# A change to a kernel

A Trainium2 kernel in raw Bass. Each change is traced through the code before it is run; then its result is given, and at the end why.

## The inputs

From the reference program:

~~~python
kernel_name = 'mk_perceiver_d2_seqx_r2_dd84e4'
~~~

The reference program's inputs, by name, type and shape:

~~~text
x: float32 [1, 512, 512]
ctx_1024: float32 [1, 8192, 512]
pos_BxS2: int32 [1, 8192]
mask_Bx1xSxS2_ik1: int32 [1, 1, 512, 8192]
L0_xattn_Wv: float32 [32, 32]
L0_xattn_Wk: float32 [32, 32]
L0_xattn_Wq: float32 [32, 32]
L0_xattn_Wo: float32 [512, 512]
L0_xattn_bo: float32 [512]
L0_attn_in_proj_w: float32 [512, 2048]
L0_attn_conv_w: float32 [1024, 4]
L0_attn_conv_b: float32 [1024]
L0_attn_x_proj_w: float32 [1024, 64]
L0_attn_dt_proj_w: float32 [32, 1024]
L0_attn_dt_proj_b: float32 [1024]
L0_attn_A_log: float32 [1024, 16]
L0_attn_D: float32 [1024]
L0_attn_out_proj_w: float32 [1024, 512]
L0_attn_ln_g: float32 [512]
L0_attn_ln_b: float32 [512]
L0_ffn_gate_w: float32 [8, 512]
L0_ffn_gate_bias: float32 [8]
L0_ffn_Wu: float32 [8, 2048, 512]
L0_ffn_bu: float32 [8, 2048]
L0_ffn_Wd: float32 [8, 512, 2048]
L0_ffn_bd: float32 [8, 512]
L0_ffn_sWu: float32 [2048, 512]
L0_ffn_sbu: float32 [2048]
L0_ffn_sWd: float32 [512, 2048]
L0_ffn_sbd: float32 [512]
L1_xattn_Wq: float32 [512, 512]
L1_xattn_Wk: float32 [512, 512]
L1_xattn_Wv: float32 [512, 512]
L1_xattn_Wo: float32 [512, 512]
L1_xattn_bo: float32 [512]
L1_attn_slope_rate: float32 [8, 1, 1]
L1_attn_qkvu_w: float32 [2048, 512]
L1_attn_qkvu_b: float32 [2048]
L1_attn_out_w: float32 [512, 512]
L1_attn_out_b: float32 [512]
L1_attn_theta: float32 [8, 1, 64]
L1_ffn_w_qkv: float32 [512, 1536]
L1_ffn_w_o: float32 [512, 512]
L1_ffn_g1: float32 [512]
L1_ffn_b1: float32 [512]
L1_ffn_wg: float32 [512, 8]
L1_ffn_w1: float32 [8, 512, 2048]
L1_ffn_bb1: float32 [8, 2048]
L1_ffn_w2: float32 [8, 2048, 512]
L1_ffn_bb2: float32 [8, 512]
L1_ffn_g2: float32 [512]
L1_ffn_b2: float32 [512]
~~~

## The kernel

This version passes the check below. Parts that the changes do not touch are left out, as marked.

~~~python
from contextlib import ExitStack
import concourse.bass as bass
from concourse import mybir
F32 = mybir.dt.float32
F32R = mybir.dt.float32r
BF16 = mybir.dt.bfloat16
F8 = mybir.dt.float8e4
I32 = mybir.dt.int32
ALU = mybir.AluOpType
ACT = mybir.ActivationFunctionType
AXIS_X = mybir.AxisListType.X
P = 128
T = 512
D = 512
S2 = 8192
TT = T // P
DT = D // P
H = 16
DH = D // H
E = 8
FF = 2048
BIG = 2.0 ** 67
NEG_BIG = -BIG
# ... lines 24 to 29 stand in the diff
DIN = 1024
NST = 16
DTR = 32
GT = DIN // P
NH = 4
# ... lines 35 to 37 left out
NU = FF // (FU * P)
class Kernel:
    def __init__(self, nc, ins, out, ctx):
# ... lines 41 to 43 left out
        self.ctx = ctx
        self.live, self.old, self.cleared = [], [], []
        self.ntmp = 0
        self.ident = self.sbuf(ctx, "ident", [P, P], F32)
        self.ident_big = self.sbuf(ctx, "ident_big", [P, P], BF16)
        self.ones = self.sbuf(ctx, "ones", [P, P], F32)
        self.x = self.sbuf(ctx, "x", [P, TT, D], F32)
        self.xnT = self.sbuf(ctx, "xnT", [P, DT, T], F32)
        self.psum = ctx.enter_context(nc.psum_tensor("psum", [P, 8, 512], F32))
    def bank(self, n):
        return self.psum[:, n, :]
    def sbuf(self, ctx, name, shape, dt):
        self.ntmp += 1
        return ctx.enter_context(self.nc.sbuf_tensor(f"{name}_{self.ntmp}", shape, dt))
    def sem(self, name, keep=False):
        self.ntmp += 1
        s = self.nc.alloc_semaphore(name=f"{name}_{self.ntmp}")
        if not keep:
            self.live.append(s)
        return s
    def clear_old(self, e):
        for s in self.old:
            e.sem_clear(s)
        self.cleared, self.old = self.old, []
    def block_over(self):
        for s in self.cleared:
            self.nc.release_semaphore(s)
        self.cleared, self.old, self.live = [], self.live, []
    def dram(self, name, shape):
        return self.nc.dram_tensor(name, shape, F32, kind="Internal").ap()
def matmuls(e, out, terms, start=True, stop=True):
    ins = None
    for n, (lhsT, rhs) in enumerate(terms):
        ins = e.matmul(out, lhsT, rhs, start=start and n == 0, stop=stop and n == len(terms) - 1)
    return ins
# ... lines 79 to 84 left out
        def _(e):
            e.dma_start(k.x[:], k.i["x"].rearrange("o (i p) d -> p (o i) d", p=P)).then_inc(s_x, 16)
            e.wait_ge(s_x, 16)
            k.clear_old(e)
# ... lines 89 to 99 left out
class Norm:
    def __init__(self, k, ctx):
# ... lines 102 to 112 left out
        self.s_xT = k.sem("s_ln_xT")
    def dve_variance(self, v, src):
# ... lines 115 to 121 left out
    def act_root(self, a):
        a.wait_ge(self.s_var, 1)
        a.activation(self.rstd[:], self.rstd[:], ACT.Sqrt).then_inc(self.s_root, 1)
    def dve_rows(self, v, dst, src):
        v.wait_ge(self.s_root, 1)
        v.reciprocal(self.rstd[:], self.rstd[:]).then_inc(self.s_rec, 1)
        v.wait_ge(self.s_rec, 1)
        for i in range(TT):
            v.tensor_scalar(dst[:, i, :], src[:, i, :], self.mv[:, i, 0:1], self.rstd[:, i:i + 1], ALU.subtract,
                            ALU.mult).then_inc(self.s_rows, 1)
# ... lines 132 to 142 left out
    def pe_turn(self, p, src):
# ... lines 144 to 151 left out
    def dve_turned(self, v, dst, gain=None):
# ... lines 153 to 162 left out
def prepare_context(k, mask_k, spare, m4, comb, wq0, wk0, xn, x_rows):
    nc, i = k.nc, k.i
    k.k0 = [k.dram(f"k0_{n}", [D, S2]) for n in ("hi", "lo")]
    k.k1 = [k.dram(f"k1_{n}", [D, S2]) for n in ("hi", "lo")]
    k.v1 = k.dram("v1_heads", [H, P, KT * DH])
    with ExitStack() as ctx:
        wk = [k.sbuf(ctx, f"wk{n}", [P, DT, D], F32R) for n in ("hi", "lo")]
# ... lines 170 to 175 left out
        norm = Norm(k, ctx)
        kept = KeptRows(k, ctx, k.i["L0_xattn_bo"], x_rows)
# ... lines 178 to 183 left out
        s_out = [k.sem("s_k1v1_stored") for _ in range(2)]
# ... lines 185 to 187 left out
        s_small, s_m4, s_m4c = k.sem("s_l0w"), k.sem("s_m4_mm"), k.sem("s_m4_copied")
        s_clear = k.sem("s_m4_clear")
        ctxT = i["ctxT"].rearrange("(k p) n -> p k n", p=P)
        maskT = i["maskT"].rearrange("(k p) q -> p k q", p=P)
        k0 = [t.rearrange("(k p) n -> p k n", p=P) for t in k.k0]
        k1 = [t.rearrange("(k p) n -> p k n", p=P) for t in k.k1]
        v1 = k.v1.rearrange("h p n -> p h n")
        def cols(s):
            return slice(s * CH, (s + 1) * CH)
        with nc.Block() as block:
            @block.sync
            def _(e):
# ... lines 200 to 214 left out
                for s in range(STEPS):
# ... lines 216 to 221 left out
                    for n in range(2):
                        e.dma_start(k0[n][:, :, cols(s)], cx[b][n][:].bitcast(F32)).then_inc(s_k0[b], 16)
                    e.wait_ge(s_klo, DT * (s + 1))
                    for n in range(2):
                        e.dma_start(k1[n][:, :, cols(s)], kst[b][n][:].bitcast(F32)).then_inc(s_out[b], 16)
                    e.wait_ge(s_vcp, VT * (s + 1))
# ... lines 228 to 235 stand in the diff
                    if s == 2:
                        kept.sp_store(e)
                kept.sp_end(e)
                for b in range(2):
                    e.wait_ge(s_k0[b], 32 * (STEPS // 2))
                    e.wait_ge(s_out[b], 48 * (STEPS // 2))
                k.clear_old(e)
            @block.tensor
            def _(e):
                for s in range(STEPS):
# ... lines 246 to 257 left out
                    for t in range(VT):
# ... lines 259 to 262 left out
                        rows = slice(t * P, (t + 1) * P)
                        matmuls(e, k.bank(4 + t), [(cx[b][x][:, c, rows], wv[a][:, c, :]) for c in range(DT)
                                                   for a, x in ((0, 0), (0, 1), (1, 0))]).then_inc(s_vmm, 1)
                    if s == 2:
                        e.wait_ge(s_small, 6 * 16)
# ... lines 268 to 281 stand in the diff
                for n, part in enumerate((wk, wv)):
                    e.wait_ge(s_win[n], 16)
                    e.activation(part[0][:], w_in[n][:].bitcast(F32), ACT.Copy).then_inc(s_whi, 1)
                for s in range(STEPS):
                    b = s % 2
                    for m in range(DT):
# ... lines 288 to 290 left out
                        if s >= 2 and m == 0:
                            e.wait_ge(s_out[b], 48 * (s // 2))
                        e.activation(kst[b][0][:, m, :], k.bank(m), ACT.Copy).then_inc(s_khi, 1)
# ... lines 294 to 300 left out
            def _(e):
# ... lines 302 to 316 left out
                for s in range(STEPS):
# ... lines 318 to 330 left out
                    if s == 2:
                        e.wait_ge(s_m4, 1)
                        e.wait_ge(s_clear, 1)
                        for g in range(4):
                            rows = slice(DH * g, DH * (g + 1))
                            e.tensor_copy(m4[rows, rows], k.bank(7)[rows, rows]).then_inc(s_m4c, 1)
                        norm.dve_turned(e, k.xnT)
        k.block_over()
PAIRS = KT // 2
WAVES = KT // 4
OUT_STEP, OUT_BACK = 18, 42
ROWS_STEP, ROWS_BACK = PAIRS - 3, KT
RECS = 8
REC_STEPS = range(OUT_STEP + 2, OUT_STEP + 2 + RECS)
def wave_step(w):
    return 2 * w + 2
# ... lines 347 to 352 stand in the diff
        self.free_at, self.used = dict.fromkeys(banks, 0), {n: -3 + j for j, n in enumerate(banks)}
        self.user = dict.fromkeys(banks)
        self._take(("rows", 0), 0, 0, first)
        for b in range(H * KT):
            h, t = divmod(b, KT)
            waves = sums.pe_waves(h)
            if t == 2 * OUT_STEP + 2 and h > 0:
                self._take(("out", h - 1), b, KT * h + OUT_BACK)
# ... lines 361 to 369 left out
        self.bank[user], self.user_before[user] = n, self.user[n]
        self.user[n], self.free_at[n], self.used[n] = user, back, b
class Sums:
    def __init__(self, by_dve, waves, by_dma, last_waves, last_by_dma):
        self.by_dve, self.waves, self.last_waves = by_dve, waves, last_waves
        self.dma_tiles, self.last_dma_tiles = by_dma, last_by_dma
        self.dve_adds = max(0, len(by_dve) - 1)
        self.first_two = 0 if by_dve else 1
        self.pool_adds = len(self.by_pool(0)) - self.first_two
# ... lines 379 to 392 left out
class KeptRows:
    def __init__(self, k, ctx, bias, rows):
        self.k, self.bias, self.rows = k, bias, rows
        self.row = k.sbuf(ctx, "out_bias", [P, D], F32)
        self.s_row, self.s_sum, self.s_kept = k.sem("s_out_bias"), k.sem("s_x_biased"), k.sem("s_x_kept")
    def sp_load(self, e):
        e.dma_start(self.row[:], self.bias.partition_broadcast(P)).then_inc(self.s_row, 16)
    def pool(self, e, norm):
        e.wait_ge(self.s_row, 16)
        e.wait_ge(norm.s_rows, TT)
        for i in range(TT):
            e.tensor_tensor(self.k.x[:, i, :], self.k.x[:, i, :], self.row[:], ALU.add).then_inc(self.s_sum, 1)
    def sp_store(self, e):
        e.wait_ge(self.s_sum, TT)
# ... lines 407 to 438 stand in the diff
    n_q, n_p = 3, 7 if masked else 16
    kring = 22 if masked else 36
# ... lines 441 to 443 left out
        sums = Sums([], [9, 10, 11], [2, 5, 8, 11, 14, 17, 24, 27, 30], [9, 10, 11, 12, 13, 14, 15], [2, 5, 8, 11, 14, 17])
    banks = Banks((0, 1, 7), 7, sums)
# ... lines 446 to 465 stand in the diff
    s_score, s_exp, s_wave = k.sem("s_score"), k.sem("s_exp"), k.sem("s_wave")
    s_pre = k.sem("s_mask_first")
# ... lines 468 to 476 left out
    def chunk_cols(c):
        return slice(c * KC, (c + 1) * KC)
# ... lines 479 to 498 left out
    with nc.Block() as block:
        @block.sync
# ... lines 501 to 510 stand in the diff
                rows = slice(h * DH, (h + 1) * DH)
                if n >= kring:
# ... lines 513 to 534 stand in the diff
                if c == 3 and h == H - 1:
                    if masked:
                        e.wait_ge(s_red, H * PAIRS)
                    e.dma_start(wo, w_out).then_inc(s_wo, 16)
            e.wait_ge(s_wave, WAVES * H)
            e.dma_start(k.x[:], x_rows).then_inc(s_xback, 16)
            k.clear_old(e)
        @block.tensor
        def _(e):
            def maxima(q):
                h, r = divmod(q, PAIRS)
                c2, i = divmod(r, TT)
                n = NKC * h + 2 * c2
# ... lines 548 to 557 stand in the diff
                ins.then_inc(s_max, 1)
            def turn_mask(q):
# ... lines 560 to 606 left out
            def sum_wave(h, w):
                first, last = sums.pe_waves(h)[0], sums.pe_waves(h)[-1]
# ... lines 609 to 616 left out
            def head_out(h):
# ... lines 618 to 621 left out
                if sums.pe_waves(h):
                    e.wait_ge(s_pesum, pe_sums(h))
                    e.matmul(out[3 * DH:4 * DH, :], k.ones[:, 0:DH], den_pe, start=True, stop=True)
                e.matmul(out[0:DH, :], comb, o_sb[:], start=True, stop=True)
                e.matmul(out[DH:2 * DH, :], k.ones[:, 0:DH], den_pool[h % 2][:, 0, :], start=True, stop=True)
                e.matmul(out[2 * DH:3 * DH, :], k.ones[:, 0:DH], den_pool[h % 2][:, 1, :], start=True, stop=True
                         ).then_inc(s_head, 1)
            def waves_after(h, p):
                for w in range(WAVES):
                    if h > 0 and wave_step(w) == p + PAIRS:
# ... lines 632 to 652 stand in the diff
                if p == OUT_STEP and h > 0:
                    head_out(h - 1)
            waves_after(H, 0)
            e.wait_ge(s_wo, 16)
            e.wait_ge(s_exp, H * KT)
# ... lines 658 to 667 left out
            for i in range(TT):
                e.wait_ge(s_div, DT + i)
                e.matmul(k.bank(2 + i), attT[:, DT - 1, i * P:(i + 1) * P], wo[:, DT - 1, :], start=False, stop=True
                         ).then_inc(s_proj, 1)
        @block.scalar
        def _(e):
            def m_hi_rows(h):
# ... lines 675 to 680 stand in the diff
                h, p = divmod(g - n_p, PAIRS)
                if p // 2 in sums.pe_waves(h):
# ... lines 683 to 689 left out
            def exponentials(b):
                e.wait_ge(s_score, b + 1)
# ... lines 692 to 695 left out
            def mask_first(b):
                wait_for_bank(e, "block", b)
                e.activation(bank_of("block", b), masks[1][:, b % KT, :], ACT.Copy, scale=BIG).then_inc(s_pre, 1)
            def take_values(h):
# ... lines 700 to 702 left out
                e.activation(o_sb[:], vbank, ACT.Copy).then_inc(s_osb, 1)
            def take_sums(h):
# ... lines 705 to 707 left out
                e.activation(den_pe, bank_of("sums", h), ACT.Copy, scale=1.0 / DH).then_inc(s_pesum, 1)
            def head_rows(h):
                g = slice(DH * (h % 4), DH * (h % 4) + DH)
                e.wait_ge(s_head, h + 1)
                out = bank_of("out", h)
                e.activation(attT[g, h // 4, :], out[0:DH, :], ACT.Copy).then_inc(s_att, 1)
# ... lines 714 to 719 stand in the diff
                    a = turned_banks(q)[0]
                    e.wait_ge(s_maskT, q + 1)
                    e.activation(masks[0][:, i, 2 * c2 * KC:2 * (c2 + 1) * KC],
                                 k.psum[:, a:a + 2, :].rearrange("p b n -> p (b n)"), ACT.Copy).then_inc(s_maskq, 1)
# ... lines 724 to 742 left out
        def _(e):
            def maxima(q):
# ... lines 745 to 769 left out
            def add_tile(h, j):
# ... lines 771 to 773 left out
                if j == 0:
                    if h >= 2:
                        e.wait_ge(s_head, h - 1)
                    e.tensor_tensor(den[:], prob[PAIRS * h % n_p], tile, ALU.add).then_inc(s_ddve, 1)
# ... lines 778 to 780 left out
            def den_sum(h):
                g = slice(DH * (h % 4), DH * (h % 4) + DH)
                e.wait_ge(s_att, 2 * h + 2)
                out = bank_of("out", h)
                if sums.pe_waves(h):
                    e.tensor_tensor(den4[g, :], den4[g, :], out[3 * DH:4 * DH, :], ALU.add).then_inc(s_dhalf, 1)
                    e.wait_ge(s_dhalf, pe_sums(h))
                e.tensor_tensor(den4[g, :], den4[g, :], out[2 * DH:3 * DH, :], ALU.add).then_inc(s_dsum, 1)
# ... lines 789 to 805 stand in the diff
                    m_lo_rows(h + 1)
                if 3 <= p < 3 + sums.dve_adds:
# ... lines 808 to 814 left out
            for i in range(TT):
# ... lines 816 to 818 left out
                e.tensor_tensor(attT[:, DT - 1, cols], attT[:, DT - 1, cols], den4[:, cols], ALU.mult).then_inc(s_div, 1)
# ... lines 820 to 824 left out
        def _(e):
            e.memset(lo_sign[rows_m, :], -1.0).then_inc(s_sign, 1)
# ... lines 827 to 832 stand in the diff
                e.wait_ge(s_dpool, sums.pool_done(h, sums.by_pool(h)[-1]))
                e.wait_ge(s_ddma[h % n_dma], 16 * sums.dma_done(h, sums.by_dma(h)[-1], n_dma))
# ... lines 835 to 844 left out
            def add_by_pool(h, p, tile):
                den, tiles = den_pool[h % 2], sums.by_pool(h)
                e.wait_ge(s_exp, 2 * (PAIRS * h + p) + 2)
                if p == tiles[1] and not sums.by_dve:
                    if h >= 2:
                        e.wait_ge(s_head, h - 1)
                    e.tensor_tensor(den[:], prob[(PAIRS * h + tiles[0]) % n_p], tile, ALU.add).then_inc(s_dpool, 1)
# ... lines 852 to 857 left out
            def divide(g):
                e.wait_ge(s_rec, RECS * (g + 1))
                e.tensor_tensor(attT[:, g, :], attT[:, g, :], den4[:], ALU.mult).then_inc(s_div, 1)
# ... lines 861 to 873 left out
    k.block_over()
def l0_cross(k):
    x_rows = k.dram("x0_kept", [P, TT, D])
    with ExitStack() as outer:
        attT = k.sbuf(outer, "attT", [P, DT, T], F32)
# ... lines 879 to 909 stand in the diff
    x_rows = k.dram("x_kept", [P, TT, D])
    with ExitStack() as outer:
        attT = k.sbuf(outer, "attT", [P, DT, T], F32)
# ... lines 913 to 964 stand in the diff
    PAD = 3
    with ExitStack() as ctx:
        w = k.sbuf(ctx, "in_proj", [P, DT, 2 * DIN], F32)
        w_part = [k.sbuf(ctx, "in_proj_" + n, [P, DT, 2 * DIN], F32R) for n in ("hi", "lo")]
        x_part = [k.sbuf(ctx, "x_" + n, [P, DT, T], F32R) for n in ("hi", "lo")]
        xn = k.sbuf(ctx, "xn", [P, TT, D], F32)
# ... lines 971 to 975 left out
        first, second = Norm(k, ctx), Norm(k, ctx)
# ... lines 977 to 1086 left out
class StepWeights:
    def __init__(self, k, ctx):
        self.xp = k.sbuf(ctx, "x_proj", [P, GT, DTR + 2 * NST], F32)
        self.dtw = k.sbuf(ctx, "dt_proj", [DTR, DIN], F32)
        self.dtb = k.sbuf(ctx, "dt_bias", [P, GT], F32)
        self.dcol = k.sbuf(ctx, "D_col", [P, GT], F32)
        self.a = k.sbuf(ctx, "A", [P, GT, NST], F32)
POOL_C = (2, 6, 10, 14)
def scan_states(k, u, zs, w, s_half):
    nc = k.nc
    rows = DTR + 2 * NST
# ... lines 1098 to 1105 left out
    with ExitStack() as tmp:
# ... lines 1107 to 1119 left out
        s_sum, s_z = k.sem("s_y_sum"), k.sem("s_yz")
# ... lines 1121 to 1132 left out
        with nc.Block() as block:
            @block.sync
            def _(e):
# ... lines 1136 to 1138 left out
                for g in range(per):
                    for n, done in enumerate((s_b, s_c)):
                        at = (n * NST + g * NH) * T
# ... lines 1142 to 1259 left out
def l0_scan(k):
# ... lines 1261 to 1263 left out
    with ExitStack() as outer:
# ... lines 1265 to 1270 left out
        with ExitStack() as ctx:
            w = k.sbuf(ctx, "out_proj", [P, GT - DT, D], F32)
            s_w, s_mm, s_x = k.sem("s_out_w"), k.sem("s_out_mm"), k.sem("s_x_added")
            with nc.Block() as block:
                @block.sync
                def _(e):
                    e.dma_start(w[:], out_w[:, DT:, :]).then_inc(s_w, 16)
                    k.clear_old(e)
# ... lines 1279 to 1287 left out
                def _(e):
                    for i in range(TT):
                        e.wait_ge(s_mm, i + 1)
                        e.tensor_tensor(k.x[:, i, :], k.x[:, i, :], k.bank(i), ALU.add).then_inc(s_x, 1)
# ... lines 1292 to 1294 left out
GRP = 4
# ... lines 1296 to 1310 left out
class Routes:
    def __init__(self, k, ctx):
        self.w01 = [k.sbuf(ctx, f"weight_{n}", [P, TT], F32) for n in range(2)]
        self.slot = [k.sbuf(ctx, f"slot_{n}", [P, TT], F32) for n in range(2)]
        self.slot_i = [k.sbuf(ctx, f"slot_int_{n}", [P, TT], I32) for n in range(2)]
        self.expert_i = k.sbuf(ctx, "spill_expert_int", [P, SPILL], I32)
class Router:
    def __init__(self, k, tmp, routes, w_gate, bias_row, softmax):
        self.k, self.to, self.w_gate, self.bias_row, self.softmax = k, routes, w_gate, bias_row, softmax
        self.s = k.sbuf(tmp, "scores", [P, TT, E], F32)
        self.before = k.sbuf(tmp, "before", [P, E, E], F32)
# ... lines 1322 to 1333 left out
        self.first = k.sbuf(tmp, "spill_first", [P, E], F32)
        self.spread = k.sbuf(tmp, "spread", [P, E, E], F32)
        self.at = k.sbuf(tmp, "slot_of_expert", [P, TT, E], F32)
# ... lines 1337 to 1360 left out
    def pe_logits(self, p):
        for i in range(TT):
            terms = [(self.k.xnT[:, c, i * P:(i + 1) * P], self.w_gate[:, c, :]) for c in range(DT)]
# ... lines 1364 to 1367 left out
    def pe_count(self, p):
        both = self.sel[2]
        p.wait_ge(self.s_sel, 1)
        p.wait_ge(self.s_const, 6)
        for i in range(TT + 1):
            terms = [(self.k.ones[:], both[:, j, :]) for j in range(i)]
# ... lines 1374 to 1377 left out
    def act(self, a):
        if self.softmax:
            a.wait_ge(self.s_step, 2)
            a.activation(self.s[:], self.s[:], ACT.Exp).then_inc(self.s_act, 1)
        else:
            a.wait_ge(self.s_logits, 1)
            a.activation(self.s[:], self.logits(), ACT.Sigmoid).then_inc(self.s_act, 1)
# ... lines 1385 to 1404 left out
        rows = [P, TT, E]
# ... lines 1406 to 1445 left out
        sel, st, n, rows = self.sel, self.s_step, self.steps, [P, TT, E]
# ... lines 1447 to 1503 left out
        self.part = [k.sbuf(tmp, f"up_bias_{n}", [P, P], F32R) for n in ("hi", "lo")]
        self.down_part = [k.sbuf(tmp, f"down_bias_{n}", [E, D], F32R) for n in ("hi", "lo")]
        self.s_mm, self.s_hi, self.s_lo = k.sem("s_bias_mm"), k.sem("s_bias_hi"), k.sem("s_bias_lo")
        self.s_out = k.sem("s_bias_stored")
    def pe(self, e):
        e.transpose(self.k.bank(6)[:, 0:P], self.cols[:], self.k.ident[:]).then_inc(self.s_mm, 1)
    def act(self, e):
        e.activation(self.down_part[0][:], self.down_b, ACT.Copy).then_inc(self.s_hi, 1)
        e.wait_ge(self.s_mm, 1)
        e.activation(self.part[0][:], self.k.bank(6)[:, 0:P], ACT.Copy).then_inc(self.s_hi, 1)
    def dve(self, e):
        e.wait_ge(self.s_hi, 1)
        e.tensor_tensor(self.down_part[1][:], self.down_b, self.down_part[0][:].bitcast(F32), ALU.subtract
                        ).then_inc(self.s_lo, 1)
        e.wait_ge(self.s_hi, 2)
        e.tensor_tensor(self.part[1][:], self.k.bank(6)[:, 0:P], self.part[0][:].bitcast(F32), ALU.subtract
                        ).then_inc(self.s_lo, 1)
    def sp(self, e):
        e.wait_ge(self.s_lo, 2)
        for n in range(2):
            e.dma_start(self.up[n].rearrange("e (m p) -> (e m) p", p=P), self.part[n][:].bitcast(F32)
                        ).then_inc(self.s_out, 16)
            e.dma_start(self.down[n], self.down_part[n][:].bitcast(F32)).then_inc(self.s_out, 16)
        e.wait_ge(self.s_out, 64)
class Rows:
    def __init__(self, k, src, part):
        self.src, self.part = src, part
        self.s_hi, self.s_lo = k.sem("s_rows_hi"), k.sem("s_rows_lo")
    def act(self, e):
        for i in range(TT):
            e.activation(self.part[0][:, i, :], self.src[:, i, :], ACT.Copy).then_inc(self.s_hi, 1)
    def dve(self, e):
        for i in range(TT):
            e.wait_ge(self.s_hi, i + 1)
            e.tensor_tensor(self.part[1][:, i, :], self.src[:, i, :], self.part[0][:, i, :].bitcast(F32), ALU.subtract
                            ).then_inc(self.s_lo, 1)
class ExpertWeights:
    def __init__(self, k, ctx, loaded, split, raw=()):
        self.loaded, self.split = loaded, split
        self.raw = [*raw] + [k.sbuf(ctx, "weight_raw", [P, FU, D], F32) for _ in range(RAW - len(raw))]
        self.hi = [k.sbuf(ctx, "weight_hi", [P, FU, D], F32R) for _ in range(RING)]
        self.lo = [k.sbuf(ctx, "weight_lo", [P, FU, D], F32R) for _ in range(RING)]
# ... lines 1546 to 1549 left out
    def act(self, e, q):
        e.wait_ge(self.s_raw[q % RAW], 16 * (q // RAW + 1))
        e.activation(self.hi[q % RING][:], self.raw[q % RAW][:], ACT.Copy).then_inc(self.s_whi, 1)
    def dve(self, e, q):
        e.wait_ge(self.s_whi, q + 1)
        e.tensor_tensor(self.lo[q % RING][:], self.raw[q % RAW][:], self.hi[q % RING][:].bitcast(F32), ALU.subtract
                        ).then_inc(self.s_wlo, 1)
# ... lines 1557 to 1564 left out
    def pool(self, e):
        for t in self.up_b + self.down_b + [self.ones2]:
            e.memset(t[:].bitcast(F32), 0.0).then_inc(self.s_zero, 1)
        e.wait_ge(self.s_zero, 5)
        e.memset(self.ones2[0:2, :].bitcast(F32), 1.0).then_inc(self.s_one, 1)
# ... lines 1570 to 1576 left out
    def sp_first(self, e, bias):
        e.wait_ge(self.s_zero, 5)
        for s in range(2):
            self.load_up(e, bias, s, slice(0, 1))
        self.load_down(e, bias, 0, slice(0, 1))
class SlotRows:
    def __init__(self, k, ctx, rows, route, early, first, spare):
        self.k, self.rows, self.route, self.early, self.spare = k, rows, route, early, spare
# ... lines 1585 to 1591 left out
    def bank(self, g, n):
        if g > 0:
            return self.k.bank(6 + n % 2)
        return self.k.bank((6, 7, 4, 5, 6, 7, 4, 5)[n] if self.early else (6 + n) % 8)
    def pool(self, e):
        e.iota(self.slot_no, [[1, GRP * P]], base=0, channel_multiplier=0, allow_small_or_imprecise_dtypes=True
               ).then_inc(self.s_no, 1)
# ... lines 1599 to 1603 left out
        at = TT * g + i
# ... lines 1605 to 1614 left out
        c, part = divmod(n, 2)
        at = 2 * DT * g + n
# ... lines 1617 to 1624 left out
    def act(self, e, g, c):
        e.wait_ge(self.s_gat, 2 * DT * g + 2 * c + 1)
        e.activation(self.xg[g % 2][0][:, c, :], self.bank(g, 2 * c), ACT.Copy).then_inc(self.s_xhi, 1)
    def dve(self, e, g, c):
        e.wait_ge(self.s_gat, 2 * DT * g + 2 * c + 2)
        e.tensor_copy(self.xg[g % 2][1][:, c, :], self.bank(g, 2 * c + 1)).then_inc(self.s_xlo, 1)
# ... lines 1631 to 1639 left out
    hi, lo, s_wlo = weights.hi, weights.lo, weights.s_wlo
# ... lines 1641 to 1866 left out
        self.acc, self.func, self.scale = acc, func, scale
# ... lines 1868 to 1870 left out
        self.part = [[[tiles.hi[2 * b + n], tiles.lo[2 * b + n]] for n in range(2)] for b in range(2)]
# ... lines 1872 to 1879 left out
    def pool(self, e, s_read):
        e.tensor_scalar(self.down_b, self.down_b, self.scale, None, ALU.mult).then_inc(self.s_part, 1)
        e.wait_ge(self.s_part, 1)
        e.wait_ge(s_read, TT)
        for i in range(TT):
            e.tensor_tensor(self.acc[:, i, :], self.acc[:, i, :], self.down_b, ALU.add).then_inc(self.s_bias, 1)
    def sp(self, e):
        for u in range(NU):
            for n, src in enumerate((self.up_w, self.down_w)):
                if u >= 2:
                    e.wait_ge(self.s_wlo, 2 * (u - 2) + n + 1)
                e.dma_start(self.raw[u % 2][n][:], src[u]).then_inc(self.s_raw[u % 2][n], 16)
# ... lines 1892 to 1976 left out
        xn = k.sbuf(outer, "xn", [P, TT, D], F32)
# ... lines 1978 to 1981 left out
        rows = Rows(k, xn, x_part)
        first = [k.sbuf(outer, f"x_then_slot_x_{n}", [P, DT, T], F32R)[:] for n in ("hi", "lo")]
# ... lines 1984 to 2115 left out
        block = k.sbuf(ctx, "head_blocks", [P, P], F32)
# ... lines 2117 to 2119 left out
        part = k.sbuf(ctx, "kv_sums", [P, 3, 2, P], F32)
        state = [k.sbuf(ctx, "state", [P, 2, TT, P], F32) for _ in range(2)]
        rs = k.sbuf(ctx, "rs", [P, TT], F32)
        xn = k.sbuf(ctx, "xn_then_gated", [P, TT, D], F32)
        gated, sq = xn, turns
        norm = Norm(k, ctx)
# ... lines 2126 to 2416 left out
        part = [k.sbuf(tmp, n, [P, DT, T], F32R) for n in ("part_hi", "part_lo")]
        norm = Norm(k, tmp)
        s_w, s_causal, s_stack = k.sem("s_ffnw"), k.sem("s_causal"), k.sem("s_stack")
        s_qkmm, s_qkcp, s_vmm, s_vcp = k.sem("s_qk_mm"), k.sem("s_qk_copied"), k.sem("s_v_mm"), k.sem("s_v_copied")
        s_hi, s_lo = k.sem("s_part_hi"), k.sem("s_part_lo")
# ... lines 2422 to 2436 left out
            def _(e):
                e.memset(causal[:], 0.0).then_inc(s_causal, 1)
                e.wait_ge(s_causal, 1)
                e.affine_select(out=causal[:], in_=causal[:], compare_op=ALU.is_ge, fill=NEG_BIG, base=(TT - 1) * P,
                                pattern=[[-1, (TT - 1) * P + T]], channel_multiplier=1)
# ... lines 2442 to 2487 left out
    s_score, s_top, s_exp, s_div = k.sem("s_score"), k.sem("s_top"), k.sem("s_exp"), k.sem("s_divided")
    s_turn, s_tdve, s_tact = k.sem("s_turned"), k.sem("s_probT_dve"), k.sem("s_probT_act")
    s_val, s_att = k.sem("s_values"), k.sem("s_att")
    scale = DH ** -0.5
# ... lines 2492 to 2497 left out
        def _(e):
            k.clear_old(e)
# ... lines 2500 to 2591 left out
        wo = k.sbuf(outer, "w_o", [P, DT, D], F32)
        xn = k.sbuf(outer, "xn", [P, TT, D], F32)
        gw = k.sbuf(outer, "gate_w", [P, DT, E], F32)
        cols = k.sbuf(outer, "up_b", [P, P], F32)
        s_wo, s_small = k.sem("s_ffn_wo", keep=True), k.sem("s_ffn_small", keep=True)
# ... lines 2597 to 2608 left out
        rows = Rows(k, hh, x_part)
# ... lines 2610 to 2617 left out
                def _(e):
                    bias.sp(e)
                    biases.sp_first(e, bias)
                    k.clear_old(e)
                @block.gpsimd
                def _(e):
                    biases.pool(e)
                    route.pool(e)
                    e.wait_ge(norm.s_rows, TT)
                    slots.pool(e)
# ... lines 2628 to 2677 left out
        s_out = [k.sem("s_out") for _ in range(TT)]
        with nc.Block() as block:
            @block.vector
            def _(e):
                last.dve_variance(e, hh)
                last.dve_rows_gained(e, k.x, hh, gain2[:], lambda m: k.x[:, m, :])
            @block.scalar
            def _(e):
                last.act_root(e)
# ... lines 2687 to 2715 left out
    ctx = a["ctx_1024"][0]
# ... lines 2717 to 2733 left out
    d["L1_xattn_WqT3"] = np.tile(a["L1_xattn_Wq"].T.reshape(D, H, 1, DH), (1, 1, 3, 1)).reshape(D, H * QROWS)
# ... lines 2735 to 2764 left out
~~~

## The check

Each version is built for the chip and then run in the instruction-level simulator with its race detector on. The run must end, and the outputs must be finite and agree with the reference within bounds. A version can fail by a data race, a semaphore race, a deadlock, NaN or inf, wrong values, a read of memory that it has not written, or a refusal by the build. The simulator fills memory that was never written with NaN and refuses most reads of bytes that still belong to an earlier tile.

## Change 1, to the kernel above

~~~diff
--- before.py
+++ after.py
@@ -24,6 +24,7 @@
 KC = 512
 NKC = S2 // KC
 LEAD = 4
+FIRST_LEAD = 2
 KT = S2 // P
 QROWS = 3 * DH
 NCH = H * NKC
@@ -228,8 +229,8 @@
                     e.dma_start(v1[:, :, s * VT * DH:(s + 1) * VT * DH], vst[b][:].rearrange("p h t d -> p h (t d)")
                                 ).then_inc(s_out[b], 16)
                     if s == 0:
-                        e.dma_start(wq0[:], i["L0_xattn_Wq"]).then_inc(s_small, 16)
-                        e.dma_start(wk0[:], i["L0_xattn_Wk"]).then_inc(s_small, 16)
+                        e.dma_start(wq0, i["L0_xattn_Wq"]).then_inc(s_small, 16)
+                        e.dma_start(wk0, i["L0_xattn_Wk"]).then_inc(s_small, 16)
                         for g in range(4):
                             e.dma_start(comb[g * DH:(g + 1) * DH, :], i["L0_xattn_WvT"]).then_inc(s_small, 16)
                         kept.sp_load(e)
@@ -268,14 +269,14 @@
                         e.wait_ge(s_vcp, VT * (s + 1))
                         for g in range(4):
                             rows = slice(DH * g, DH * (g + 1))
-                            ins = e.matmul(k.bank(7)[rows, rows], wq0[:], wk0[:], start=True, stop=True)
+                            ins = e.matmul(k.bank(7)[rows, rows], wq0, wk0, start=True, stop=True)
                         ins.then_inc(s_m4, 1)
                         e.wait_ge(s_klo, DT * (s + 1))
                         norm.pe_turn(e, xn)
                         e.wait_ge(norm.s_xT, DT)
             @block.gpsimd
             def _(e):
-                e.memset(m4[:], 0.0).then_inc(s_clear, 1)
+                e.memset(m4, 0.0).then_inc(s_clear, 1)
                 kept.pool(e, norm)
             @block.scalar
             def _(e):
@@ -347,6 +348,11 @@
 def waves_done(g):
     h, p = divmod(g, PAIRS)
     return WAVES * h + p // 2 + 1
+def maxima_at(g):
+    late = LEAD - FIRST_LEAD
+    if g < late:
+        return [PAIRS + FIRST_LEAD + 2 * g + n for n in range(2)]
+    return [g + PAIRS + LEAD]
 class Banks:
     def __init__(self, banks, first, sums):
         self.bank, self.user_before = {}, {}
@@ -407,32 +413,111 @@
         e.dma_start(self.rows, self.k.x[:]).then_inc(self.s_kept, 16)
     def sp_end(self, e):
         e.wait_ge(self.s_kept, 16)
-class Queries:
-    def __init__(self, k, ctx):
-        self.k = k
+class MixedQueries:
+    banks, needed, parts = (2, 3, 4, 5), {0: 2, 1: 4}, range(0, 4)
+    def __init__(self, k, prob, mix):
+        self.k, self.mix = k, mix
         self.dram = [k.dram(f"q_{n}_{k.ntmp}", [D, T]) for n in ("hi", "lo")]
-        self.part = [k.sbuf(ctx, f"q_{n}", [P, DT, T], F32R) for n in ("hi", "lo")]
+        at = self.parts.start
+        self.part = [prob[:, at + 2 * n:at + 2 * n + 2, :, :].rearrange("p n a t -> p (n a) t").bitcast(F32R) for n in range(2)]
         self.s_mm, self.s_hi, self.s_lo = k.sem("s_q_mm"), k.sem("s_q_hi"), k.sem("s_q_lo")
         self.s_out = k.sem("s_q_stored")
-    def pe(self, e, terms):
+    first_k = 3
+    def sp_first(self, e, load_k):
+        for n in range(self.first_k):
+            load_k(n)
+    def sp_rest(self, e):
+        pass
+    def sp_head(self, e, h, q_stack, s_q):
+        if h == 0:
+            e.wait_ge(self.s_lo, 1)
+        rows = slice(h * DH, (h + 1) * DH)
+        for g, part in enumerate((0, 1, 0)):
+            e.dma_start(q_stack[g * DH:(g + 1) * DH, :].bitcast(F32), self.part[part][rows, 0, :].bitcast(F32)).then_inc(s_q, 16)
+    def sp_store(self, e):
+        e.wait_ge(self.s_lo, DT)
+        for n in range(2):
+            e.dma_start(self.dram[n].rearrange("(c p) t -> p c t", p=P), self.part[n].bitcast(F32)).then_inc(self.s_out, 16)
+    def pe_chunk(self, e, c):
+        e.matmul(self.k.bank(self.banks[c]), self.mix, self.k.xnT[:, c, :], start=True, stop=True).then_inc(self.s_mm, 1)
+    def pe_first(self, e):
         for c in range(DT):
-            matmuls(e, self.k.bank(2 + c), terms(c)).then_inc(self.s_mm, 1)
+            self.pe_chunk(e, c)
+    def pe_between(self, e, q):
+        pass
     def act(self, e):
         for c in range(DT):
             e.wait_ge(self.s_mm, c + 1)
-            e.activation(self.part[0][:, c, :], self.k.bank(2 + c), ACT.Copy).then_inc(self.s_hi, 1)
-    def dve(self, e):
+            e.activation(self.part[0][:, c, :], self.k.bank(self.banks[c]), ACT.Copy).then_inc(self.s_hi, 1)
+    def dve_chunk(self, e, c):
+        e.wait_ge(self.s_hi, c + 1)
+        e.tensor_tensor(self.part[1][:, c, :], self.k.bank(self.banks[c]), self.part[0][:, c, :].bitcast(F32), ALU.subtract
+                        ).then_inc(self.s_lo, 1)
+    def dve_first(self, e):
         for c in range(DT):
-            e.wait_ge(self.s_hi, c + 1)
-            e.tensor_tensor(self.part[1][:, c, :], self.k.bank(2 + c), self.part[0][:, c, :].bitcast(F32), ALU.subtract
-                            ).then_inc(self.s_lo, 1)
-    def sp(self, e):
-        for n, done in enumerate((self.s_hi, self.s_lo)):
-            e.wait_ge(done, DT)
-            e.dma_start(self.dram[n].rearrange("(c p) t -> p c t", p=P), self.part[n][:].bitcast(F32)
-                        ).then_inc(self.s_out, 16)
-        e.wait_ge(self.s_out, 32)
-def cross_attention(k, ctx, q_hi_lo, k_hi_lo, v_heads, wo, w_out, x_rows, comb, scale, masks, attT):
+            self.dve_chunk(e, c)
+    def dve_between(self, e, q):
+        pass
+    def pool(self, e):
+        pass
+class ProjectedQueries(MixedQueries):
+    banks, needed, parts = (6, 7, 0, 1), {}, range(10, 14)
+    first_k = 8
+    def __init__(self, k, ctx, prob, comb, x_rows):
+        super().__init__(k, prob, None)
+        self.comb = comb
+        self.wq3 = prob[:, 0:6, :, :].rearrange("p n a t -> p (n a t)").rearrange("p (c h n) -> p c h n", c=DT, n=QROWS)
+        self.wq = prob[:, 6:8, :, :].rearrange("p n a t -> p (n a) t")
+        self.xn = prob[:, 8:10, :, :].rearrange("p n a t -> p (n a) t")
+        self.norm = Norm(k, ctx)
+        self.kept = KeptRows(k, ctx, k.i["L1_xattn_bo"], x_rows)
+        self.s_wq3, self.s_wq, self.s_comb = k.sem("s_wq3"), k.sem("s_wq"), k.sem("s_comb")
+    def sp_first(self, e, load_k):
+        e.dma_start(self.wq3, self.k.i["L1_xattn_WqT3"].rearrange("(k p) (h n) -> p k h n", p=P, n=QROWS)
+                    ).then_inc(self.s_wq3, 16)
+        self.kept.sp_load(e)
+        for n in range(self.first_k):
+            load_k(n)
+    def sp_rest(self, e):
+        self.kept.sp_store(e)
+        self.kept.sp_end(e)
+    def pe_piece(self, e, c, d):
+        ins = e.matmul(self.k.bank(self.banks[c]), self.wq[:, d, c * P:(c + 1) * P], self.k.xnT[:, d, :], start=d == 0,
+                       stop=d == DT - 1)
+        if d == DT - 1:
+            ins.then_inc(self.s_mm, 1)
+    def pe_first(self, e):
+        self.norm.pe_turn(e, self.xn)
+        e.wait_ge(self.s_wq, DT)
+        e.wait_ge(self.norm.s_xT, DT)
+        for c in range(2):
+            for d in range(DT):
+                self.pe_piece(e, c, d)
+    def pe_between(self, e, q):
+        if q < 2 * DT:
+            self.pe_piece(e, 2 + q // DT, q % DT)
+    def act(self, e):
+        self.norm.act_root(e)
+        e.wait_ge(self.s_wq3, 16)
+        for c in range(DT):
+            e.activation(self.wq[:, c, :].rearrange("p (h n) -> p h n", n=DH), self.wq3[:, c, :, 0:DH], ACT.Copy
+                         ).then_inc(self.s_wq, 1)
+        super().act(e)
+    def dve_first(self, e):
+        for g in range(4):
+            rows = slice(g * DH, (g + 1) * DH)
+            e.tensor_copy(self.comb[rows, :], self.k.ident[rows, rows]).then_inc(self.s_comb, 1)
+        self.norm.dve_variance(e, self.k.x)
+        self.norm.dve_rows(e, self.xn, self.k.x)
+        self.norm.dve_turned(e, self.k.xnT)
+        for c in range(2):
+            self.dve_chunk(e, c)
+    def dve_between(self, e, q):
+        if q in (5, 9):
+            self.dve_chunk(e, 2 + (q - 5) // 4)
+    def pool(self, e):
+        self.kept.pool(e, self.norm)
+def cross_attention(k, ctx, lead, prob_all, den4, k_hi_lo, v_heads, wo, w_out, x_rows, comb, scale, masks, attT):
     nc = k.nc
     masked = masks is not None
     rows_m = slice(QROWS, QROWS + 2)
@@ -446,20 +531,20 @@
     q_stack = [k.sbuf(ctx, "q_stack", [QROWS + 2, T], F32R) for _ in range(n_q)]
     k_ring = k.sbuf(ctx, "k_ring", [QROWS + 2, kring, KC], F32R)
     v_buf = [k.x[:, j, :] for j in range(4)]
-    prob = [k.sbuf(ctx, "prob", [P, 2, T], F32)[:] for _ in range(n_p - 2)] + [k.xnT[:, 0:2, :], k.xnT[:, 2:4, :]]
+    prob = [prob_all[:, n, :, :] for n in range(n_p - 2)] + [k.xnT[:, 0:2, :], k.xnT[:, 2:4, :]]
     row_max = k.sbuf(ctx, "row_max", [P, TT, NKC // 2], F32)
     top2 = k.sbuf(ctx, "row_top2", [P, TT, 2], F32)
     den_pool = [k.sbuf(ctx, "den_pool", [P, 2, T], F32) for _ in range(2)]
     n_dma, merge_step = (1, 1) if masked else (2, 3)
     den_dma = [k.sbuf(ctx, "den_dma", [P, 2, T], F32) for _ in range(n_dma)]
     den_pe = prob[(PAIRS * (H - 1) + 24) % n_p][:, 0, :] if not sums.waves else k.sbuf(ctx, "den_pe", [P, T], F32)[:]
-    den4 = k.sbuf(ctx, "den_of_4_heads", [P, T], F32)
     lo_sign = k.sbuf(ctx, "lo_sign", [QROWS + 2, 1], F32)
     o_sb = k.sbuf(ctx, "o_sb", [P, T], F32)
-    s_k = [k.sem("s_k") for _ in range(kring)]
+    s_k = [k.sem("s_k") for _ in range(kring // 2)]
     s_v = [k.sem("s_v") for _ in range(4)]
     s_q = [k.sem("s_q") for _ in range(n_q)]
     s_wo, s_xback = k.sem("s_wo"), k.sem("s_x_back")
+    s_warm = k.sem("s_exp_ready")
     s_sign, s_ring = k.sem("s_lo_sign"), k.sem("s_ring_init")
     s_max, s_red = k.sem("s_max_mm"), k.sem("s_max_reduced")
     s_top, s_topT, s_mhi, s_mlo = k.sem("s_top"), k.sem("s_top_turned"), k.sem("s_m_hi"), k.sem("s_m_lo")
@@ -501,10 +586,9 @@
         def _(e):
             def load_q(h):
                 rows = slice(h * DH, (h + 1) * DH)
-                if h >= n_q:
-                    e.wait_ge(s_score, KT * (h - n_q + 1))
+                e.wait_ge(s_score, KT * (h - n_q + 1))
                 for g, part in enumerate((0, 1, 0)):
-                    e.dma_start(q_stack[h % n_q][g * DH:(g + 1) * DH, :].bitcast(F32), q_hi_lo[part][rows, :]
+                    e.dma_start(q_stack[h % n_q][g * DH:(g + 1) * DH, :].bitcast(F32), lead.dram[part][rows, :]
                                 ).then_inc(s_q[h % n_q], 16)
             def load_k(n):
                 h, c = divmod(n, NKC)
@@ -513,22 +597,29 @@
                     e.wait_ge(s_score, 4 * (n - kring) + 4)
                 for g, part in enumerate((0, 0, 1)):
                     e.dma_start(k_ring[g * DH:(g + 1) * DH, n % kring, :].bitcast(F32),
-                                k_hi_lo[part][rows, chunk_cols(c)]).then_inc(s_k[n % kring], 16)
+                                k_hi_lo[part][rows, chunk_cols(c)]).then_inc(s_k[n % kring // 2], 16)
             def load_v(m):
                 if m >= 4:
                     e.wait_ge(s_wave, WAVES * (m - 4) // 4 + WAVES // 4)
                 e.dma_start(v_buf[m % 4], v_heads[m // 4][:, m % 4 * T:(m % 4 + 1) * T]).then_inc(s_v[m % 4], 16)
-            load_q(0)
-            for n in range(kring):
+            lead.sp_first(e, load_k)
+            for h in range(n_q):
+                lead.sp_head(e, h, q_stack[h], s_q[h])
+            first = lead.first_k
+            for n in range(first, min(kring, first + 8)):
                 load_k(n)
-            load_q(1)
+            lead.sp_store(e)
+            for n in range(first + 8, kring):
+                load_k(n)
+            lead.sp_rest(e)
             for m in range(4):
                 load_v(m)
+            e.wait_ge(lead.s_out, 32)
             for n in range(NCH):
                 h, c = divmod(n, NKC)
                 if n + kring < NCH:
                     load_k(n + kring)
-                if c == 1 and h + 2 < H:
+                if c == 1 and n_q <= h + 2 < H:
                     load_q(h + 2)
                 if c % 4 == 1 and 4 <= 4 * h + c // 4 + 3 < 4 * H:
                     load_v(4 * h + c // 4 + 3)
@@ -548,10 +639,11 @@
                 if r == 0:
                     e.wait_ge(s_q[h % n_q], 48 * (h // n_q + 1))
                 if i == 0:
-                    e.wait_ge(s_k[n % kring], 48 * (n // kring + 1))
-                    e.wait_ge(s_k[(n + 1) % kring], 48 * ((n + 1) // kring + 1))
+                    e.wait_ge(s_k[n % kring // 2], 96 * (n // kring + 1))
                 if q >= 2:
                     e.wait_ge(s_red, q - 1)
+                if q in lead.needed:
+                    e.wait_ge(lead.s_lo, lead.needed[q])
                 for a in range(2):
                     ins = e.matmul(max_banks(q)[:, a * KC:(a + 1) * KC], q_stack[h % n_q][0:QROWS, i * P:(i + 1) * P],
                                    k_ring[0:QROWS, (n + a) % kring, :], start=True, stop=True)
@@ -632,21 +724,26 @@
                         wave(h - 1, w)
                     elif h < H and wave_step(w) == p:
                         wave(h, w)
+            lead.pe_first(e)
             if masked:
                 turn_mask(0)
                 turn_mask(1)
-            for q in range(PAIRS + LEAD):
+            for q in range(PAIRS + FIRST_LEAD):
                 if q == PAIRS + 1:
                     max_rows(0)
                 maxima(q)
+                lead.pe_between(e, q)
                 if masked and q + 2 < PAIRS:
                     turn_mask(q + 2)
             for g in range(H * PAIRS):
                 h, p = divmod(g, PAIRS)
                 scores(2 * g)
-                if g + PAIRS + LEAD < H * PAIRS:
-                    maxima(g + PAIRS + LEAD)
+                first, *second = maxima_at(g)
+                if first < H * PAIRS:
+                    maxima(first)
                 scores(2 * g + 1)
+                for q in second:
+                    maxima(q)
                 waves_after(h, p)
                 if p == ROWS_STEP and h + 1 < H:
                     max_rows(h + 1)
@@ -675,6 +772,10 @@
                 e.wait_ge(s_topT, h + 1)
                 e.activation(q_stack[h % n_q][rows_m, :], bank_of("rows", h)[rows_m, :], ACT.Copy).then_inc(s_mhi, 1)
             def tile_free(g):
+                if g in lead.parts:
+                    e.wait_ge(lead.s_out, 32)
+                    for n in range(n_q):
+                        e.wait_ge(s_q[n], 48)
                 if g < n_p:
                     return
                 e.wait_ge(s_wave, waves_done(g - n_p))
@@ -714,6 +815,8 @@
                 if h % 4 == 0 and h > 0:
                     e.wait_ge(s_div, h // 4)
                 e.activation(den4[g, :], out[DH:2 * DH, :], ACT.Copy).then_inc(s_att, 1)
+            lead.act(e)
+            e.activation(den4[0:1, 0:1], k.ones[0:1, 0:1], ACT.Exp).then_inc(s_warm, 1)
             if masked:
                 for q in range(PAIRS):
                     c2, i = divmod(q, TT)
@@ -789,17 +892,20 @@
             def reciprocal(g, cols):
                 e.wait_ge(s_dsum, 4 * (g + 1))
                 e.reciprocal(den4[:, cols], den4[:, cols]).then_inc(s_rec, 1)
+            lead.dve_first(e)
             e.wait_ge(s_sign, 2)
-            for q in range(PAIRS + LEAD):
+            for q in range(PAIRS + FIRST_LEAD):
                 if q == PAIRS + 1:
                     m_lo_rows(0)
                 maxima(q)
+                lead.dve_between(e, q)
                 if q == PAIRS - 1:
                     top_of_rows(0)
             for g in range(H * PAIRS):
                 h, p = divmod(g, PAIRS)
-                if g + PAIRS + LEAD < H * PAIRS:
-                    maxima(g + PAIRS + LEAD)
+                for q in maxima_at(g):
+                    if q < H * PAIRS:
+                        maxima(q)
                 if p == LAST_SUM and h + 1 < H:
                     top_of_rows(h + 1)
                 if p == PAIRS - 2 and h + 1 < H:
@@ -827,6 +933,8 @@
             e.wait_ge(s_sign, 1)
             e.memset(lo_sign[QROWS:QROWS + 1, :], 0.0).then_inc(s_sign, 1)
             for n in range(kring):
+                if n == 12:
+                    lead.pool(e)
                 e.memset(k_ring[rows_m, n, :].bitcast(F32), -1.0).then_inc(s_ring, 1)
             e.wait_ge(s_ring, kring)
             def merge(h):
@@ -879,31 +987,16 @@
         with ExitStack() as ctx:
             mask_k = k.sbuf(ctx, "mask_k", [P, KT, T], F8)
             comb = k.sbuf(ctx, "comb", [P, DH], F32)
+            den4 = k.sbuf(ctx, "den_of_4_heads", [P, T], F32)
+            m4, wq, wk = den4[:, 0:P], den4[0:DH, P:P + DH], den4[0:DH, P + DH:P + 2 * DH]
             with ExitStack() as tmp:
                 spare = k.sbuf(tmp, "spare", [P, DT, D], F32)
-                m4 = k.sbuf(tmp, "m4", [P, P], F32)
-                wq = k.sbuf(tmp, "wq", [DH, DH], F32)
-                wk = k.sbuf(tmp, "wk", [DH, DH], F32)
                 prepare_context(k, mask_k, spare, m4, comb, wq, wk, attT, x_rows)
-                q = Queries(k, tmp)
-                with k.nc.Block() as block:
-                    @block.sync
-                    def _(e):
-                        q.sp(e)
-                        k.clear_old(e)
-                    @block.tensor
-                    def _(e):
-                        q.pe(e, lambda c: [(m4[:], k.xnT[:, c, :])])
-                    @block.scalar
-                    def _(e):
-                        q.act(e)
-                    @block.vector
-                    def _(e):
-                        q.dve(e)
-                k.block_over()
             mask_q = k.sbuf(ctx, "mask_q", [P, TT, S2], BF16)
+            prob = k.sbuf(ctx, "prob", [P, 5, 2, T], F32)
+            lead = MixedQueries(k, prob, m4)
             wo = mask_q[:, 0, 0:2 * DT * D].bitcast(F32).rearrange("p (c n) -> p c n", c=DT)
-            cross_attention(k, ctx, q.dram, k.k0, k.i["ctx_heads"], wo,
+            cross_attention(k, ctx, lead, prob, den4, k.k0, k.i["ctx_heads"], wo,
                             k.i["L0_xattn_WoT"].rearrange("(k p) n -> p k n", p=P),
                             x_rows, comb[:], D ** -0.5, (mask_q, mask_k), attT)
 def l1_cross(k):
@@ -913,52 +1006,10 @@
         wo = k.sbuf(outer, "w_out", [P, DT, D], F32)
         with ExitStack() as ctx:
             comb = k.sbuf(ctx, "comb", [P, DH], F32)
-            with ExitStack() as tmp:
-                wq3 = k.sbuf(tmp, "wq3", [P, DT, H, QROWS], F32)
-                wq = k.sbuf(tmp, "wq", [P, DT, D], F32)
-                xn = k.sbuf(tmp, "xn", [P, TT, D], F32)
-                norm = Norm(k, tmp)
-                q = Queries(k, tmp)
-                s_wq3, s_wq = k.sem("s_wq3"), k.sem("s_wq")
-                kept = KeptRows(k, tmp, k.i["L1_xattn_bo"], x_rows)
-                with k.nc.Block() as block:
-                    @block.sync
-                    def _(e):
-                        e.dma_start(wq3[:], k.i["L1_xattn_WqT3"].rearrange("(k p) (h n) -> p k h n", p=P, n=QROWS)
-                                    ).then_inc(s_wq3, 16)
-                        kept.sp_load(e)
-                        kept.sp_store(e)
-                        q.sp(e)
-                        kept.sp_end(e)
-                        k.clear_old(e)
-                    @block.gpsimd
-                    def _(e):
-                        kept.pool(e, norm)
-                    @block.vector
-                    def _(e):
-                        for g in range(4):
-                            rows = slice(g * DH, (g + 1) * DH)
-                            e.tensor_copy(comb[rows, :], k.ident[rows, rows])
-                        norm.dve_variance(e, k.x)
-                        norm.dve_rows(e, xn, k.x)
-                        norm.dve_turned(e, k.xnT)
-                        q.dve(e)
-                    @block.scalar
-                    def _(e):
-                        norm.act_root(e)
-                        e.wait_ge(s_wq3, 16)
-                        for c in range(DT):
-                            e.activation(wq[:, c, :].rearrange("p (h n) -> p h n", n=DH), wq3[:, c, :, 0:DH], ACT.Copy
-                                         ).then_inc(s_wq, 1)
-                        q.act(e)
-                    @block.tensor
-                    def _(e):
-                        norm.pe_turn(e, xn)
-                        e.wait_ge(s_wq, DT)
-                        e.wait_ge(norm.s_xT, DT)
-                        q.pe(e, lambda c: [(wq[:, d, c * P:(c + 1) * P], k.xnT[:, d, :]) for d in range(DT)])
-                k.block_over()
-            cross_attention(k, ctx, q.dram, k.k1, k.v1, wo[:], k.i["L1_xattn_WoT"].rearrange("(k p) n -> p k n", p=P),
+            den4 = k.sbuf(ctx, "den_of_4_heads", [P, T], F32)
+            prob = k.sbuf(ctx, "prob", [P, 14, 2, T], F32)
+            lead = ProjectedQueries(k, ctx, prob, comb, x_rows)
+            cross_attention(k, ctx, lead, prob, den4, k.k1, k.v1, wo[:], k.i["L1_xattn_WoT"].rearrange("(k p) n -> p k n", p=P),
                             x_rows, comb[:], DH ** -0.5, None, attT)
 def scan_inputs(k, u, zs, w_steps):
     nc = k.nc
~~~

### Trace

1. Hunks in diff order.
- `FIRST_LEAD = 2`, `maxima_at`: the prologue runs PAIRS+2 = 34 maxima (KT = 64, PAIRS = 32), and trips g = 0, 1 run two each.
- `prepare_context`: `wq0`, `wk0`, `m4` become views of `den4` (columns 0:128, 128:160, 160:192).
- `MixedQueries` (layer 0): parts in `prob` slots 0..3, banks 2..5, sems `s_mm`, `s_hi`, `s_lo`, `s_out`.
- `ProjectedQueries` (layer 1): `wq3` slots 0..5, `wq` 6..7, `xn` 8..9, parts 10..13, banks 6, 7, 0, 1, new `s_comb`.
- `cross_attention`: `prob` sliced from `prob_all`, `s_k` halved, `s_warm`, new SP order, `tile_free` waits, a warm-up Exp into `den4[0:1, 0:1]`, `lead.pool` at n == 12.
- `l0_cross`, `l1_cross`: the query blocks are removed.

2. Maxima coverage. Prologue q = 0..33. g = 0 gives [34, 35], g = 1 gives [36, 37], g = 2 gives 2+32+4 = 38, and g = 475 gives 511, the last below 512. PE and DVE walk the same list, each q once and in rising order, so `s_max` and `s_red` count as before.

3. Shared `s_k`. Can a wait be met by the wrong chunk? `n = NKC*h + 2*c2` is even and kring (22, 36) is even, so chunks n and n+1 share `s_k[n % kring // 2]`. Each chunk is three DMAs of 16, so a pair gives 96. Layer 0, n = 0 waits 96 and needs chunks 0 and 1. Chunk 22 adds to the same semaphore only after `s_score >= 4`, and scores follow all prologue maxima on PE, so 96 was already passed. n = 22 waits 192 and needs chunks 22 and 23. Chunk 44 waits `s_score >= 92` (block 91, trip g = 45), while the maximum for n = 22 (h = 1, c2 = 3, q = 44) issues at g = 8. The lead is 36 pairs, about 18 chunks, which is under 22. Every wait asks for the full sum of the DMAs that can be in flight. Any `s_k` wait inside `scores` is left out.

4. Query heads. `sp_head` for h = 0..2 reads rows 0:96 of part chunk 0 after `s_lo >= 1`. The DVE subtract behind that increment waited `s_hi >= 1`, so both parts are covered. The guard `n_q <= h + 2` starts `load_q` at head 3, after `e.wait_ge(lead.s_out, 32)`, so the DRAM copy has landed. `s_q[0]` reaches 48 from `sp_head` and 96 from `load_q(3)`, matching `48 * (h // n_q + 1)`.

5. Aliases in `prob`. The exponentials into parts slots (g = 0..3, or 10..13) wait `s_out >= 32` and each `s_q >= 48`, covering both DMA readers. In layer 1, `wq3` is last read by ACT copies whose `s_wq` PE waits on. `wq` and `xn` are last read by PE before any score. The exps wait `s_score`, an increment on a later matmul. The Trainium skill, "PSUM — Partial Sum Buffer", states that matmuls complete in program order, so that increment also covers those reads and the `xnT` reads. The same page says that an increment attached to the engine instruction fires on completion and that one on a trailing nop is not a completion signal; the line that raises `s_score` is not printed.

6. Banks. `max_banks`, `turned_banks` and `pe_turn` are left out. The printed waits fit banks 2..5 alternating: maxima(0) needs `s_lo >= 2` (banks 2, 3) and maxima(1) needs `s_lo >= 4`. In layer 1 bank 7 is drained by `dve_chunk(1)`, ahead of the DVE maxima whose `s_red` PE waits on before `max_rows(0)`. Banks 0 and 1 are drained at q = 5 and q = 9, long before the scores. `turn_mask(0)` follows `pe_first` with no printed wait on `s_lo`; its banks and waits are not printed, so nothing rests on it.

7. Deadlock chain, layer 1. `pe_between` finishes chunk 2 at q = 3 and chunk 3 at q = 7. DVE takes them after maxima(5) and maxima(9). Maxima 0..9 need chunks 0..5, all inside `first_k = 8`. `sp_store` waits `s_lo >= 4` after chunks 0..15 are issued, and maxima up to q = 9 need none later. `lead.pool` waits `s_rows`, which DVE raises without Pool. `kept.sp_store` waits `s_sum`, then `load_v` overwrites `k.x` after `sp_end`. No cycle appears.

8. `comb` in layer 1. `s_comb` has no printed waiter. The later DVE increments (`s_rows`, `s_red`) come from the same FIFO engine, and `head_out` sits behind many of them. The read is far downstream of the copies.

9. `m4` and `den4` before the block. Pool writes `m4` with `e.memset(m4, 0.0)` and DVE fills the diagonal blocks, both in the earlier block. `wq0` and `wk0` columns are disjoint from `m4`. The warm-up write to `den4[0, 0]` overlaps `m4[0, 0]`, which `pe_chunk` reads. In layer 0 `lead.act` ends with `e.wait_ge(self.s_mm, 4)`, raised by the last `pe_chunk` matmul, so the read completes before the warm-up issues. That write-after-read is closed by the `s_mm` wait.

10. The warm-up against later writers. `e.activation(den4[0:1, 0:1], k.ones[0:1, 0:1], ACT.Exp).then_inc(s_warm, 1)` writes partition 0, column 0. `s_warm` is created in this diff, and every use of a new name lies in the diff: there is no `wait_ge(s_warm, ...)`. The next write of those bytes is in `head_rows(0)`: g = 0:32, `e.activation(den4[g, :], out[DH:2 * DH, :], ACT.Copy)`, also on ACT. Is it ordered through another chain? `head_rows(0)` waits `s_head >= 1`. `head_out(0)` follows scores and waves on PE, and ACT raises `s_osb` in `take_values` and `s_exp` after the warm-up. Pool's `add_by_pool` waits `s_exp`, and `head_out` reads `den_pool`, so PE must wait on that work (the waits are in left-out lines 618 to 621). That same skill page states the ScalarE queue is strict FIFO, and the chain passes through an increment from a later ACT instruction. Both values are written by one engine, a full head apart, and the second overwrites the first. DVE's `den_sum` reads only after `s_att`. The pair is ordered if later ACT increments stand for the earlier instruction. That is likely but not stated outright for completion.

11. Operands and space. F32R views of F32 `prob` keep 4-byte elements and dim 0 on partitions. `wq3` holds 6·2·512 = 6144 = 4·16·96 elements. In layer 0, `prob` is still 5·4 KiB and `den4` 2 KiB, only allocated earlier. In layer 1, `Norm` and `KeptRows` tiles (about 2 KiB plus small ones) now live through the attention; the total cannot be formed. `s_k` drops by 11 or 18, offsetting the new semaphores.

12. Weighing. No printed line gives a certain fault. The possible ones: unprinted mask-turn banks against banks 2..5 (step 6), layer 1 space (step 11), and the unwaited warm-up write (step 10). The riskiest new access is the warm-up write over `m4[0, 0]`, closed by `e.wait_ge(self.s_mm, c + 1)` at c = 3. The forecast is a pass, with a data race as the main alternative.

Verdict before the run: it passes the check (chance of passing: 57 in 100).

### Result

The version failed with a data race.

~~~text
RaceCondition: Serialization hazard (Pool instruction with Q7 core 0 writing SBUF partitions 96-111 then Pool instruction with Q7 core 6 writing SBUF partitions 96-111): the earlier instruction is Pool instruction #632 and engine Pool is only synchronized with Pool instructions through #619 when the current instruction issues; two Q7 cores both reading, or both writing, the same 16 SBUF partitions at the same time can corrupt data and hang the Pool engine (seen on trn2 hardware). Make the Pool engine wait for the earlier instruction's completion before it issues the current one.
Earlier instruction:
I-35729 :  PL Memset out=[dt.float32@k_ring_431_set+1775104:[[18432, 2], [1, 512]]] mode=Const constant=3212836864  update:S[s_ring_init_470]++1
Current instruction:
I-35732 :  PL TensorTensor wait:S[s_ln_rows_418]>=4 out=[dt.float32@x_4_set:[[2048, 128], [1, 512]]] in=[dt.float32@x_4_set:[[2048, 128], [1, 512]], dt.float32@out_bias_421_set:[[512, 128], [1, 512]]] op=AluOpType.add  update:S[s_x_biased_423]++1
~~~

## Trying a fix

Pool cores count from an operand's start partition. `e.memset(k_ring[rows_m, n, :].bitcast(F32), -1.0)` starts at 96, so core 0 writes 96-111; the `KeptRows.pool` add to `k.x` spans all 128 partitions, so core 6 writes them. The second `lo_sign` memset is #620, making #632 the twelfth ring memset. The change's `if n == 12:` and `lead.pool(e)` put the add straight after it. Its `s_ln_rows` wait covers DVE, while Pool's own wait, `s_sign >= 1`, reaches only #619.

A repair must wait for `s_ring` to reach 12 before the adds. The reverse pair is equally open: memset 12 follows the adds with no wait on `s_sum`. A wait for TT inside `ProjectedQueries.pool` closes it, leaving layer 0's empty `pool` alone and the early placement intact.

~~~diff
--- before.py
+++ after.py
@@ -518,4 +518,5 @@
     def pool(self, e):
         self.kept.pool(e, self.norm)
+        e.wait_ge(self.kept.s_sum, TT)
 def cross_attention(k, ctx, lead, prob_all, den4, k_hi_lo, v_heads, wo, w_out, x_rows, comb, scale, masks, attT):
     nc = k.nc
@@ -935,4 +936,5 @@
             for n in range(kring):
                 if n == 12:
+                    e.wait_ge(s_ring, n)
                     lead.pool(e)
                 e.memset(k_ring[rows_m, n, :].bitcast(F32), -1.0).then_inc(s_ring, 1)
~~~

At n == 12 exactly twelve ring memsets have been issued, so `s_ring >= 12` can be met and covers #632; `s_sum >= TT` then separates the four adds from memset 12. Both semaphores count Pool's own earlier work, and later increments come after the waits, so neither a deadlock nor a semaphore race is expected. No space is added. The remaining risk is a second layer 1 fault hidden behind this one, likely in unprinted bank or Pool lines. Chance of passing: 82 in 100.

The patched version passed the check.

The run confirms that both waits together clear the race; neither was run alone, and the patched version was not run on a chip. They order the Pool pairs themselves, curing the fault, and give up the adds' overlap with the memsets on either side. Layer 0 also waits on `s_ring`, unneeded there. "A repair must wait for `s_ring` to reach 12" is too strong: the adds could also run before every ring memset, after a wait for `s_sign` to reach 2 and ahead of a wait for `s_sum` to reach TT; that order was not run.

## Why change 1 failed

The deciding rule comes from the message: two Q7 cores may not both write, or both read, the same 16 partitions at once, even in different tensors. The message reports harm on trn2.

Before the change, layer 1's `kept.pool` ran in the earlier query block, before any ring memset, and `e.wait_ge(s_ring, kring)` separated the unbroken memsets from the Pool work after them. The kernel passed the check in that order.

The trace in hindsight. Step 1 listed "`lead.pool` at n == 12". Step 7 then tested it only for deadlock: "`lead.pool` waits `s_rows`, which DVE raises without Pool." No step looked at its neighbours on Pool, so the order there went unexamined. The printed code shows memsets on `rows_m` (partitions 96 and 97), then 128-partition adds, then more memsets. The Trainium skill, "GPSIMD Engine Reference", warns that consecutive Pool instructions are no barrier between cores, which was reason to check.

Step 12's "No printed line gives a certain fault" did not hold: under the message's core rule the printed memsets and adds are the fault. Its ranking missed this pair, and its forecast of a pass was wrong. The counts in steps 2, 3 and 7 hold. Step 1 listed the column ranges in another order than the names: `m4` has 0:128, `wq` 128:160 and `wk` 160:192; this did not affect the outcome. The unwaited `s_warm` and `s_comb`, and the same banks and space, remain in the patched version, so the check accepted them; that settles nothing about the chip.

To carry over. When a change moves Pool work in among other Pool instructions, compare the partition ranges of neighbours, even on different tensors. Where operands with different start partitions put two cores on the same 16 partitions, both reading or both writing, look for a wait on the earlier instruction's completion, on both sides of the insertion.
